# Normalisation of one tile per group moved to GpSimd, with the Vector engine's node-phase order adjusted

A Trainium2 kernel in raw Bass, reviewed for correctness before it was run.

## The reference

~~~python
import numpy as np
import jax
import jax.numpy as jnp
def _softmax(x, axis=-1):
    return jax.nn.softmax(x, axis=axis)
def _gelu(x):
    return jax.nn.gelu(x, approximate=True)
def _silu(x):
    return jax.nn.silu(x)
def _sigmoid(x):
    return jax.nn.sigmoid(x)
def _layernorm(x, axis=-1, eps=1e-05):
    m = jnp.mean(x, axis=axis, keepdims=True)
    v = jnp.var(x, axis=axis, keepdims=True)
    return (x - m) / jnp.sqrt(v + eps)
def _scatter_add(tgt, idx, src, axis=0):
    return tgt.at[idx].add(src)
def _segment_sum(src, seg, n):
    return jax.ops.segment_sum(src, seg, n)
kernel_name = 'mk_gnn_resnorm_d1_gnn_r32_7b1ed2'
def setup_inputs(seed: int=0):
    np.random.seed(seed)
    _w = jnp.asarray
    def _rec_inputs():
        import jax
        import jax.numpy as jnp
        _gk = jax.random.key(seed)
        x = -0.0005121 + 1.001 * jax.random.normal(jax.random.fold_in(_gk, 1), (50000, 160), jnp.float32)
        src = jax.random.randint(jax.random.fold_in(_gk, 2), (50000,), 0, 50000, jnp.int32)
        dst = jax.random.randint(jax.random.fold_in(_gk, 3), (50000,), 0, 50000, jnp.int32)
        _o = jnp.argsort(dst, stable=True)
        src = src[_o]
        dst = dst[_o]
        edge_attr_16 = -0.000191324 + 0.999809 * jax.random.normal(jax.random.fold_in(_gk, 12), (50000, 16), jnp.float32)
        edge_attr_4 = 0.000126197 + 0.999763 * jax.random.normal(jax.random.fold_in(_gk, 13), (50000, 4), jnp.float32)
        node_vec1 = jax.random.uniform(jax.random.fold_in(_gk, 14), (50000, 1), jnp.float32, 0.0, 1)
        return (x, src, dst, edge_attr_16, edge_attr_4, node_vec1)
    x, src, dst, edge_attr_16, edge_attr_4, node_vec1 = _rec_inputs()
    def _L0_gnn_setup():
        import jax, jax.numpy as jnp
        import numpy as np
        N = 625
        E = 10000
        MUL0 = 64
        MUL1 = 32
        FC_IN = 16
        FC_H = 64
        WNUM = 192
        key = jax.random.key(seed)
        ks = jax.random.split(key, 16)
        return {'x': jax.random.normal(ks[0], (N, MUL0 + 3 * MUL1), jnp.float32), 'node_attr': jnp.ones((N, 1), jnp.float32), 'edge_scalars': jax.random.normal(ks[1], (E, FC_IN), jnp.float32), 'edge_attr_sh': jax.random.normal(ks[2], (E, 4), jnp.float32), 'edge_src': jax.random.randint(ks[3], (E,), 0, N), 'edge_dst': jax.random.randint(ks[4], (E,), 0, N), 'Wfc1': jax.random.normal(ks[5], (FC_IN, FC_H), jnp.float32), 'Wfc2': jax.random.normal(ks[6], (FC_H, WNUM), jnp.float32), 'Wsc0': jax.random.normal(ks[7], (MUL0, MUL0), jnp.float32), 'Wsc1': jax.random.normal(ks[8], (MUL1, MUL1), jnp.float32), 'Wl1_0': jax.random.normal(ks[9], (MUL0, MUL0), jnp.float32), 'Wl1_1': jax.random.normal(ks[10], (MUL1, MUL1), jnp.float32), 'Wl2_s': jax.random.normal(ks[11], (MUL0 + MUL1, MUL0), jnp.float32), 'Wl2_v': jax.random.normal(ks[12], (MUL0 + MUL1, MUL1), jnp.float32), 'Wa': 0.1 * jax.random.normal(ks[13], (MUL0 + MUL1, 1), jnp.float32)}
    _L0_gnn_all = _L0_gnn_setup()
    _L0_gnn_in = {k: v for k, v in _L0_gnn_all.items() if k in ('Wfc1', 'Wfc2', 'Wsc0', 'Wsc1', 'Wl1_0', 'Wl1_1', 'Wl2_s', 'Wl2_v', 'Wa')}
    del _L0_gnn_all
    return {'x': x, 'src': src, 'dst': dst, 'edge_attr_16': edge_attr_16, 'edge_attr_4': edge_attr_4, 'node_vec1': node_vec1, 'L0_gnn_Wfc1': _L0_gnn_in['Wfc1'], 'L0_gnn_Wfc2': _L0_gnn_in['Wfc2'], 'L0_gnn_Wsc0': _L0_gnn_in['Wsc0'], 'L0_gnn_Wsc1': _L0_gnn_in['Wsc1'], 'L0_gnn_Wl1_0': _L0_gnn_in['Wl1_0'], 'L0_gnn_Wl1_1': _L0_gnn_in['Wl1_1'], 'L0_gnn_Wl2_s': _L0_gnn_in['Wl2_s'], 'L0_gnn_Wl2_v': _L0_gnn_in['Wl2_v'], 'L0_gnn_Wa': _L0_gnn_in['Wa']}
def reference(x, src, dst, edge_attr_16, edge_attr_4, node_vec1, L0_gnn_Wfc1, L0_gnn_Wfc2, L0_gnn_Wsc0, L0_gnn_Wsc1, L0_gnn_Wl1_0, L0_gnn_Wl1_1, L0_gnn_Wl2_s, L0_gnn_Wl2_v, L0_gnn_Wa):
    import jax
    import jax.numpy as jnp
    def _L0_gnn_ref(x, node_attr, edge_scalars, edge_attr_sh, edge_src, edge_dst, Wfc1, Wfc2, Wsc0, Wsc1, Wl1_0, Wl1_1, Wl2_s, Wl2_v, Wa):
        import jax, jax.numpy as jnp
        import numpy as np
        N = 625
        E = 10000
        MUL0 = 64
        MUL1 = 32
        FC_IN = 16
        FC_H = 64
        WNUM = 192
        n = x.shape[0]
        x0 = x[:, :MUL0]
        x1 = x[:, MUL0:].reshape(n, MUL1, 3)
        a = node_attr
        h = jax.nn.silu(edge_scalars @ (Wfc1 / jnp.sqrt(jnp.float32(FC_IN))))
        w = h @ (Wfc2 / jnp.sqrt(jnp.float32(FC_H)))
        w0 = w[:, :64]
        w1 = w[:, 64:128]
        w2 = w[:, 128:160]
        w3 = w[:, 160:192]
        inv8 = 1.0 / jnp.sqrt(jnp.float32(MUL0))
        inv32 = 1.0 / jnp.sqrt(jnp.float32(MUL1))
        sc = jnp.concatenate([x0 @ Wsc0 * a * inv8, (jnp.einsum('num,uv->nvm', x1, Wsc1) * a[..., None] * inv32).reshape(n, 3 * MUL1)], axis=1)
        f0 = x0 @ Wl1_0 * a * inv8
        f1 = jnp.einsum('num,uv->nvm', x1, Wl1_1) * a[..., None] * inv32
        e0 = f0[edge_src]
        e1 = f1[edge_src]
        sh0 = edge_attr_sh[:, :1]
        sh1 = edge_attr_sh[:, 1:4]
        mid0 = w0 * e0 * sh0
        mid1 = w3 * jnp.einsum('eum,em->eu', e1, sh1) / jnp.sqrt(3.0)
        mid2 = w1[:, :, None] * e0[:, :, None] * sh1[:, None, :]
        mid3 = w2[:, :, None] * e1 * sh0[:, :, None]
        cnt = jnp.clip(jax.ops.segment_sum(jnp.ones(edge_dst.shape, x.dtype), edge_dst, num_segments=n), 1.0)
        def smean(v):
            s = jax.ops.segment_sum(v, edge_dst, num_segments=n)
            return s / cnt.reshape((n,) + (1,) * (v.ndim - 1))
        n0, n1 = (smean(mid0), smean(mid1))
        n2, n3 = (smean(mid2), smean(mid3))
        scal = jnp.concatenate([n0, n1], axis=1)
        vec = jnp.concatenate([n2, n3], axis=1)
        inv96 = 1.0 / jnp.sqrt(jnp.float32(MUL0 + MUL1))
        alpha = scal @ Wa * a * inv96
        out_s = scal @ Wl2_s * a * inv96
        out_v = jnp.einsum('num,uv->nvm', vec, Wl2_v) * a[..., None] * inv96
        conv = jnp.concatenate([out_s, out_v.reshape(n, 3 * MUL1)], axis=1)
        return sc + alpha * conv
    x = _layernorm(x + _L0_gnn_ref(x, node_vec1, edge_attr_16, edge_attr_4, src, dst, L0_gnn_Wfc1, L0_gnn_Wfc2, L0_gnn_Wsc0, L0_gnn_Wsc1, L0_gnn_Wl1_0, L0_gnn_Wl1_1, L0_gnn_Wl2_s, L0_gnn_Wl2_v, L0_gnn_Wa), axis=-1)
    return x
_drawn_inputs = setup_inputs
def setup_inputs(seed=0):
    import zlib
    import numpy as np
    out = dict(_drawn_inputs(seed))
    spreads = {}
    factors = {'edge_attr_16': 8.0,
     'edge_attr_4': 8.0,
     'L0_gnn_Wfc1': 8.0,
     'L0_gnn_Wfc2': 8.0,
     'L0_gnn_Wl1_0': 8.0,
     'L0_gnn_Wl1_1': 8.0,
     'L0_gnn_Wl2_s': 8.0,
     'L0_gnn_Wl2_v': 8.0,
     'L0_gnn_Wa': 8.0}
    for name, (base, spread) in spreads.items():
        noise = np.random.default_rng([zlib.crc32(name.encode()), seed]).standard_normal(out[name].shape)
        drawn = base * np.exp(spread * noise) if base else spread * noise
        out[name] = jnp.asarray(drawn.astype(out[name].dtype))
    for name, factor in factors.items():
        out[name] = (out[name] * factor).astype(out[name].dtype)
    return out
~~~

## The kernel before

This version passed the check below.

Parts that the change does not touch are left out, as marked.

~~~python
from contextlib import ExitStack
from functools import partial
import concourse.bass as bass
from concourse import mybir
P = 128
F32 = mybir.dt.float32
I32 = mybir.dt.int32
ALU = mybir.AluOpType
ACT = mybir.ActivationFunctionType
AX_X = mybir.AxisListType.X
MUL0, MUL1 = 64, 32
VEC = 3 * MUL1
D = MUL0 + VEC
FC_IN, FC_H = 16, 64
HID = MUL0 + MUL1
BLOCK = 8
PAIRS = BLOCK // 2
QUAD = 4
GAT_RING = 4
SHA_RING = 6
AHEAD = 2
CONSTANTS = 14
TABLES = 18
STARTS = 44
FLAG = 56
GROUP = 4
CYCLE = GROUP * P
RING = 4
X_RING = 6
PART = 6
LAST_GROUPS = 4
EPS = 1e-5
XW = 1 + D
G_TURNED = MUL1
G_SPREAD = MUL1 + XW
G_Q = 0, G_SPREAD + MUL0 + 1
G_X1 = G_Q[0] + MUL1, G_Q[1] + MUL1
G_A = G_X1[0] + VEC, G_SPREAD + MUL0
G_X0 = G_A[0] + 1
GW = 2 * (G_X1[1] - G_X1[0])
GATE, CNT, LABEL = 0, 1 + D, 2 + D
SW = 2 + D
AW = 3 + D
RCNT, GRA = SW, SW + 1
LAB, RSTD = GRA + 1, GRA + 1 + 6
HALF = 64
WP = 60
WC_ROWS = 3
WINDOW = WC_ROWS * WP
Y_A = MUL1
Y_C = Y_A + 1 + D
YW = Y_C + 1 + MUL0
W_H = 0
W_W = W_H + 2 * P
W_E0 = W_W + 2 * P
W_E1 = W_E0 + P
W_YA = W_E1 + P
W_Y1 = W_YA + MUL1 + 1 + MUL0
W_SA = W_Y1 + VEC + 1 + MUL0
W_SB = W_SA + P
WC = W_SB + P
LAST = D - P
def gnn_kernel(nc, turned, spread, x_g, src_t, dst_t, dst_rows, sh_t, ea_t, weights, out):
    NP = turned.shape[0]
    T = src_t.shape[1]
    NB = T // BLOCK
    NQ = T // 2
    NS = T // QUAD
    NG = NP // (P * GROUP)
    NT = NP // P
    EP = T * P
    BASE = EP + WINDOW
    ROWS = NP + P
    EARLY = -(-RING * GROUP * WINDOW // (BLOCK * P))
    FILL = max(f for f in range(1, 9) if ROWS // P % f == 0)
    CH = 4
# ... lines 77 to 80 left out
    rows = nc.dram_tensor("rows", [BASE + ROWS, AW], F32, kind="Internal").ap()
    starts_dram = nc.dram_tensor("starts_dram", [CH * P], F32, kind="Internal").ap()
    with ExitStack() as ctx:
        def sb(name, shape, dt=F32):
            return ctx.enter_context(nc.sbuf_tensor(name, shape, dt))
        def sem(name):
            return ctx.enter_context(nc.semaphore(name))
        ps = ctx.enter_context(nc.psum_tensor("ps", [P, 8, 512], F32))
# ... lines 89 to 259 left out
        g_added = sem("g_added")
        x_in = [sem(f"x_in{n}") for n in range(X_RING)]
        win_in = [sem(f"win_in{b}") for b in range(RING)]
        xa_ready = sem("xa_ready")
        hot_ready = sem("hot_ready")
        agg_done = sem("agg_done")
        agg_ready = sem("agg_ready")
        xt_ready = sem("xt_ready")
        xt_out = sem("xt_out")
        sc_ready = sem("sc_ready")
        cnt_ready = sem("cnt_ready")
        rcnt_ready = sem("rcnt_ready")
        ra_ready = sem("ra_ready")
        gra_ready = sem("gra_ready")
        coef_ready = sem("coef_ready")
        pre_ready = sem("pre_ready")
        res_ready = sem("res_ready")
        stats_ready = sem("stats_ready")
        std_ready = sem("std_ready")
        lab_ready = sem("lab_ready")
        rstd_ps_ready = sem("rstd_ps_ready")
        rstd_ready = sem("rstd_ready")
        shift_ready = sem("shift_ready")
        fin_ready = sem("fin_ready")
        last_fin_ready = sem("last_fin_ready")
        stored = [sem(f"stored{b}") for b in range(2)]
        block = ctx.enter_context(nc.Block())
        def edge_steps(step, between={}):
            for d in range(NS + 3):
                step(d)
                if d in between:
                    between[d]()
        def alive(d, behind):
            return 0 <= d - behind < NS
        def node_steps(engine, step):
            for g in range(NG + 8):
                step(g // RING, g % RING)
        def group_alive(i, b, behind):
            return not isinstance(i, int) or 0 <= RING * i + b - behind < NG
        def group_has(i, b, behind):
            return not isinstance(i, int) or RING * i + b - behind >= 0
        def groups(i, b, behind=0):
            return RING * i + (b - behind + 1)
        def side(h):
            return slice(h * HALF, h * HALF + WP)
        def block_rows(ap, first):
            return ap[bass.ds(first * P, P), :]
        @block.sync
        def _(sp):
# ... lines 309 to 362 left out
            def load_windows(i, b):
# ... lines 364 to 368 left out
                if group_has(i, b, RING):
                    sp.wait_ge(agg_done, groups(i, b, RING))
                for k in (0, 2, 1, 3):
                    first = firsts[k]
# ... lines 373 to 421 left out
            n = NG // 2 - 2
            sp.wait_ge(fin_ready, NG - 3)
            sp.wait_ge(last_fin_ready, 1)
            sp.dma_start(block_rows(out, n),
                         fin[:, 2 * (n % 2):2 * (n % 2) + 2].rearrange("p g k w -> p (g k w)")
                         ).then_inc(stored[n % 2], 16)
            n, half = NG // 2 - 1, GROUP * D
            for g in range(2):
                sp.wait_ge(fin_ready, NG - 2 + g)
                sp.wait_ge(last_fin_ready, 1 + g)
                sp.dma_start(block_rows(out, n)[:, g * half:(g + 1) * half],
                             fin[:, 2 * (n % 2) + g].rearrange("p k w -> p (k w)")
                             ).then_inc(stored[n % 2], 16)
            for h in range(2):
                sp.wait_ge(stored[h], 16 * ((NG // 2 + 1 - h) // 2 + (h == n % 2)))
        @block.gpsimd
        def _(pool):
            nc.gpsimd.memset(ident[:], 0.0).then_inc(consts_set, 1)
            nc.gpsimd.memset(msg[:, :, CNT], 1.0).then_inc(consts_ready, 1)
            nc.gpsimd.memset(ones[:], 1.0).then_inc(consts_ready, 1)
            nc.gpsimd.memset(eps[:], EPS).then_inc(consts_ready, 1)
            pool.wait_ge(consts_set, 1)
            nc.gpsimd.affine_select(out=ident[:], in_=ident[:], compare_op=ALU.not_equal, fill=1.0,
                                    base=0, pattern=[[-1, P]], channel_multiplier=1
                                    ).then_inc(consts_ready, 1)
            pool.wait_ge(srcs_in, 16)
            def more_constants():
                for ap, pattern, base, mult in (
                        (columns[:].rearrange("p k e -> p (k e)"), [[1, 2 * P]], 0, 0),
                        (bound[:], [[P * P, CH]], 0, P),
                        (node_base[:], [[P, NT]], BASE, 0),
                        (g_label[:], [[1, ROWS // P]], 0, ROWS // P),
                        (g_spare[:], [[0, 1]], NP, 1)):
                    nc.gpsimd.iota(ap.bitcast(I32), pattern=pattern, base=base,
                                   channel_multiplier=mult).then_inc(iotas_set, 1)
                pool.wait_ge(iotas_set, 5)
                nc.gpsimd.iota(columns[HALF:P].rearrange("p k e -> p (k e)").bitcast(I32),
                               pattern=[[1, 2 * P]], base=2 * P,
                               channel_multiplier=0).then_inc(iotas_set, 1)
                pool.wait_ge(iotas_set, 6)
                nc.gpsimd.memset(pads[:], 0.0).then_inc(pads_set, 1)
                nc.gpsimd.memset(later_mask[:], 1.0).then_inc(pads_set, 1)
                nc.gpsimd.memset(win[:, :, :, :, LABEL], -1.0).then_inc(pads_set, 1)
                pool.wait_ge(pads_set, 3)
                nc.gpsimd.memset(pads[:, :, LABEL], -1.0).then_inc(pads_ready, 1)
                nc.gpsimd.affine_select(out=later_mask[:], in_=later_mask[:],
                                        compare_op=ALU.is_gt, fill=0.0, base=0,
                                        pattern=[[1, P]], channel_multiplier=-1
                                        ).then_inc(mask_ready, 1)
            def step(d):
                if not alive(d, 0):
                    return
                if d == 2 * BLOCK // QUAD:
                    pool.wait_ge(more_srcs_in, 16)
                for k in range(2):
                    slot = d % GAT_RING * 2 + k
                    if d >= GAT_RING:
                        pool.wait_ge(t_ready, 2 * (d - GAT_RING) + k + 1)
                    pool.sem_inc(gather_go, 1)
                    for t, of, first in ((0, turned, G_TURNED), (1, spread, G_SPREAD)):
                        tile = QUAD * d + 2 * k + t
                        pool.indirect_dma_start(
                            out=gat[:, slot, first:first + of.shape[1]], out_offset=None, in_=of,
                            in_offset=bass.IndirectOffsetOnAxis(ap=srcs[:, tile:tile + 1], axis=0)
                        ).then_inc(gathered[2 * slot + t], 16)
            def find_windows():
                pool.wait_ge(at_tile_i_ready, 1)
                for c in range(CH):
                    pool.indirect_dma_start(
                        out=picked[:, c, :], out_offset=None,
                        in_=dst_rows.rearrange("(t p) -> t p", p=P),
                        in_offset=bass.IndirectOffsetOnAxis(ap=at_tile_i[:, c:c + 1], axis=0)
                    ).then_inc(picked_in, 16)
            edge_steps(step, {CONSTANTS: more_constants, STARTS - 6: find_windows})
            pool.wait_ge(prepared, 1)
            with pool.If(pool.value_load(general_i[0:1, 0:1], min_val=0, max_val=1) != 0):
                with pool.Fori(0, T) as t:
                    pool.wait_ge(g_sum_ready, t + 1)
                    pool.wait_ge(g_row_ready, t + 1)
                    pool.sem_inc(g_scatter_go, 1)
                    pool.indirect_dma_start(
                        out=rows, out_offset=bass.IndirectOffsetOnAxis(ap=g_row[:, 0:1], axis=0),
                        in_=g_sum[:], in_offset=None, compute_op=ALU.add).then_inc(g_added, 16)
            def step(i, b):
                b0, b3 = b % 2, (b - 3) % 2
                if group_alive(i, b, 0):
                    n = (RING * i + b) % X_RING
                    pool.wait_ge(x_in[n], 16 * ((RING * i + b) // X_RING + 1))
                    if group_has(i, b, 2):
                        pool.wait_ge(xt_ready, groups(i, b, 2))
                    nc.gpsimd.tensor_tensor(
                        xa[:, b0, GROUP, :].rearrange("p (k w) -> p k w", k=GROUP),
                        xin[:, n, :, 1 + P:XW],
                        xin[:, n, :, 0:1].broadcast_to([P, GROUP, LAST]), ALU.mult)
                    nc.gpsimd.tensor_tensor(
                        xa[:, b0, 0:GROUP, :], xin[:, n, :, 1:1 + P],
                        xin[:, n, :, 0:1].broadcast_to([P, GROUP, P]), ALU.mult
                    ).then_inc(xa_ready, 1)
                if group_alive(i, b, 3):
                    slot = (b - 3) % RING
                    pool.wait_ge(agg_ready, groups(i, b, 3))
                    pool.wait_ge(pre_ready, groups(i, b, 3))
                    if group_has(i, b, 3 + RING):
                        pool.wait_ge(fin_ready, groups(i, b, 3 + RING))
                    nc.gpsimd.tensor_tensor(res[:, slot], agg[:, b3], pre[:, b3], ALU.add
                                            ).then_inc(res_ready, 1)
            node_steps(pool, step)
        @block.tensor
        def _(pe):
            pe.wait_ge(weights_in, 32)
            pe.wait_ge(consts_ready, 4)
            def first_layer(q):
                if q >= 1:
                    pe.wait_ge(h_out, 2 * q)
                    pe.wait_ge(t_out, 2 * q)
                if q % 2 == 0 and q // 2 >= 2 and (q // 2 - 2) % PART == 0:
                    pe.wait_ge(features_in[(q // 2 - 2) // PART], 16)
                for k in range(2):
                    half = slice(k * 4 * FC_IN, (k + 1) * 4 * FC_IN)
                    w = W_H + q % 2 * P
                    nc.tensor.matmul(h_ps[:, k], wt[half, w:w + P], eas[half, q // 2, :],
                                     start=True, stop=True)
            def turn(q, k):
                pe.wait_ge(q_ready, q + 1)
                slot = q % GAT_RING * 2 + k
                nc.tensor.transpose(t_ps[:, k, 0, :], gat[:, slot, G_X0:G_X0 + P], ident[:])
                for t in range(2):
                    last = nc.tensor.transpose(t_ps[:, k, 1 + t, :],
                                               gat[:, slot, G_Q[t]:G_Q[t] + P], ident[:])
                last.then_inc(t_ready, 1)
            def weigh(q):
# ... lines 553 to 625 left out
            def step(i, b):
                if group_alive(i, b, 0):
                    if group_has(i, b, 1):
                        pe.wait_ge(xt_out, groups(i, b, 1))
                    pe.wait_ge(xa_ready, groups(i, b))
                    for k in range(GROUP + 1):
                        last = nc.tensor.transpose(xt_ps[:, k, :], xa[:, b % 2, k, :], ident[:])
                    last.then_inc(xt_ready, 1)
                if group_alive(i, b, 1):
                    b1 = (b - 1) % 2
                    pe.wait_ge(hot_ready, groups(i, b, 1))
                    if group_has(i, b, 3):
                        pe.wait_ge(agg_ready, groups(i, b, 3))
                    for k in range(2):
                        for c in range(WC_ROWS):
# ... lines 641 to 645 left out
                    last.then_inc(agg_done, 1)
                    pe.wait_ge(xt_out, groups(i, b, 1))
                    if group_has(i, b, 2):
                        pe.wait_ge(pre_ready, groups(i, b, 2))
                    for k in range(GROUP):
                        nc.tensor.matmul(sca_ps[:, k, :], xt[:, b1, k, :],
# ... lines 652 to 660 left out
        def _(act):
            act.wait_ge(consts_ready, 4)
            nc.scalar.activation(std[:, 0, 0:1], eps[:], ACT.Silu).then_inc(table_ready, 1)
            def take_turned(q, k):
                p, b = 2 * q + k, q % 2
                act.wait_ge(t_ready, p + 1)
                if q >= 2:
                    act.wait_ge(w_ready, q - 1)
                    act.wait_ge(e_ready, q - 1)
                nc.scalar.activation(h_sb[:, b, k, :], h_ps[:, k], ACT.Silu,
                                     scale=FC_IN ** -0.5).then_inc(h_out, 1)
                nc.scalar.activation(t_sb[:, b, :, k, :], t_ps[:, k], ACT.Copy).then_inc(t_out, 1)
            def take_second(q, k):
                p = 2 * q + k
                for t in range(2):
                    act.wait_ge(y_ready[t], p + 1)
                    if p >= 2:
                        act.wait_ge(msg_ready[t], p - 1)
                    nc.scalar.activation(z[:, k, t, 0:1 + MUL0], y_ps[k][:, t, Y_C:YW],
                                         ACT.Copy).then_inc(zc_ready[t], 1)
            def step(d):
# ... lines 682 to 686 left out
                if alive(d, 1):
                    q = d - 1
                    act.wait_ge(e_ready, q + 1)
                    for t in range(2):
                        if q >= 1:
                            act.wait_ge(mid_ready[t], q)
                        nc.scalar.activation(e_sb[:, t, :], e_ps[:, t], ACT.Copy
                                             ).then_inc(e_out[t], 1)
            edge_steps(step)
            def take_std(g):
                past = g % RING
                act.wait_ge(stats_ready, g + 1)
                if g >= RING:
                    act.wait_ge(rstd_ready, g + 1 - RING)
                else:
                    act.wait_ge(table_ready, 1)
                nc.scalar.activation(std[:, past], stats[:, past, :, 2], ACT.Sqrt,
                                     scale=1.0 / D, bias=eps[:, 0:1]).then_inc(std_ready, 1)
            def normalise(g, tiles):
                past = g % RING
                act.wait_ge(shift_ready, g + 1)
                if g >= RING:
                    act.wait_ge(stored[past // 2], 16 * (g // RING))
                for k in range(tiles):
                    last = nc.scalar.activation(fin[:, past, k, :], res[:, past, k, :],
                                                ACT.Identity, bias=shift[:, past, k:k + 1],
                                                scale=rstd[:, past, k:k + 1])
                last.then_inc(fin_ready, 1)
            def step(i, b):
                b0, old = b % 2, RING * i + b - 5
                if 0 <= old <= NG - LAST_GROUPS:
                    take_std(old)
                if old == NG - LAST_GROUPS:
                    take_std(old + 1)
                if group_alive(i, b, 0):
                    act.wait_ge(xt_ready, groups(i, b))
                    if group_has(i, b, 2):
                        act.wait_ge(sc_ready, groups(i, b, 2))
                    nc.scalar.activation(xt[:, b0, 0:GROUP].rearrange("p k e -> p (k e)"),
                                         ps[:, 0, :], ACT.Copy)
                    nc.scalar.activation(xt[:, b0, GROUP], xt_ps[:, GROUP, :], ACT.Copy
                                         ).then_inc(xt_out, 1)
                if group_alive(i, b, 2):
                    act.wait_ge(coef_ready, groups(i, b, 2))
                    if group_has(i, b, 4):
                        act.wait_ge(res_ready, groups(i, b, 4))
                    for k in range(GROUP):
                        last = nc.scalar.activation(agg[:, b0, k, :], agg_ps[b0][:, k, 1:1 + D],
                                                    ACT.Copy, scale=coef[:, b0, k:k + 1])
                    last.then_inc(agg_ready, 1)
                if group_alive(i, b, 2) and group_alive(i, b, 2 - X_RING):
                    g = RING * i + b - 2
                    act.wait_ge(pre_ready, g + 1)
                    act.wait_ge(ra_ready, g + 1)
                    act.dma_start(xin[:, g % X_RING].rearrange("p k w -> p (k w)"),
                                  block_rows(x_g, g + X_RING)).then_inc(x_in[g % X_RING], 16)
                if b % 2 == 1 and 1 <= old <= NG - LAST_GROUPS:
                    act.wait_ge(fin_ready, old)
                    n = (old - 2) // 2
                    act.dma_start(block_rows(out, n),
                                  fin[:, 2 * (n % 2):2 * (n % 2) + 2].rearrange(
                                      "p g k w -> p (g k w)")).then_inc(stored[n % 2], 16)
                if 0 <= old < NG - LAST_GROUPS:
                    normalise(old, GROUP)
                elif old == NG - LAST_GROUPS:
                    take_std(old + 2)
                    normalise(old, GROUP)
                    normalise(old + 2, GROUP)
                    take_std(old + 3)
                    normalise(old + 3, GROUP // 2)
            node_steps(act, step)
        @block.vector
        def _(dve):
            dve.wait_ge(tables_in, 16)
            dve.wait_ge(consts_ready, 4)
            def slots(q):
                return slice(q % GAT_RING * 2, q % GAT_RING * 2 + 2)
            def prepare(q):
                ring = q % SHA_RING
                if q == 2 * BLOCK // QUAD:
                    dve.wait_ge(sh_rest_in, 16)
                for n in range(QUAD):
                    dve.wait_ge(gathered[q % GAT_RING * QUAD + n], 16 * (q // GAT_RING + 1))
                if q >= SHA_RING:
                    dve.wait_ge(msg_ready[1], 2 * (q - SHA_RING) + 2)
                step = G_A[1] - G_A[0]
                a = gat[:, slots(q), G_A[0]:G_A[0] + 2 * step].rearrange(
                    "p k (t w) -> p k t w", t=2)[:, :, :, 0:1]
                nc.vector.tensor_tensor(
                    sha[:, ring].rearrange("p (k t) m -> p k t m", t=2),
                    shs[:, QUAD * q:QUAD * (q + 1), :].rearrange("p (k t) m -> p k t m", t=2),
                    a.broadcast_to([P, 2, 2, 4]), ALU.mult).then_inc(sha_ready, 1)
                tiles = gat[:, slots(q), :].rearrange("p k (t w) -> p (k t) w", t=2)
                if q >= 1:
                    dve.wait_ge(q_ready, q)
                dve.wait_ge(sha_ready, q + 1)
                nc.vector.tensor_tensor(
                    qprod[:],
                    tiles[:, :, G_X1[0]:G_X1[0] + VEC].rearrange("p t (m u) -> p t m u", m=3),
                    sha[:, ring, :, 1:4].unsqueeze(3).broadcast_to([P, QUAD, 3, MUL1]),
                    ALU.mult).then_inc(qprod_ready, 1)
                dve.wait_ge(qprod_ready, q + 1)
                nc.vector.tensor_reduce(tiles[:, :, G_Q[0]:G_Q[0] + MUL1],
                                        qprod[:].rearrange("p t m u -> p t u m"), AX_X,
                                        ALU.add).then_inc(q_ready, 1)
            def multiply(q, t):
                dve.wait_ge(w_ready, q + 1)
# ... lines 794 to 796 left out
                nc.vector.tensor_tensor(
                    mid[:, q % 2, t].rearrange("p c k e -> p (c k e)"), w_ps[:, t], e_sb[:, t],
                    ALU.mult).then_inc(mid_ready[t], 1)
            def label(q):
                half = slice(q % 2 * QUAD, (q % 2 + 1) * QUAD)
# ... lines 802 to 805 left out
            def finish(q, k):
                p, ring, y = 2 * q + k, q % SHA_RING, y_ps[k]
                for t in range(2):
# ... lines 809 to 812 left out
                    nc.vector.tensor_tensor(
                        z[:, k, t, 1 + MUL0:].rearrange("p (m v) -> p m v", m=3),
                        y[:, t, 0:MUL1].unsqueeze(1).broadcast_to([P, 3, MUL1]),
                        sha[:, ring, n, 1:4].unsqueeze(2).broadcast_to([P, 3, MUL1]),
                        ALU.mult).then_inc(zb_ready[t], 1)
                    dve.wait_ge(zb_ready[t], p + 1)
                    nc.vector.scalar_tensor_tensor(
                        out=msg[:, q % 2 * QUAD + n, 0:1 + D], in0=y[:, t, Y_A:Y_C],
                        scalar=sha[:, ring, n, 0:1], in1=z[:, k, t, :],
                        op0=ALU.mult, op1=ALU.add).then_inc(msg_ready[t], 1)
            def step(d):
                if alive(d, 2):
# ... lines 825 to 980 left out
            nc.vector.tensor_scalar(wy[:, 0:W_Y1 - W_YA], wt[:, W_YA:W_Y1], inv_fc * inv8 * inv96,
                                    None, ALU.mult).then_inc(wy_ready, 1)
            nc.vector.tensor_scalar(wy[0:MUL1, W_Y1 - W_YA:W_SA - W_YA], wt[0:MUL1, W_Y1:W_SA],
                                    inv_fc * inv32 * inv96 * 3 ** -0.5, None,
                                    ALU.mult).then_inc(wy_ready, 1)
            for m in range(3):
                part = slice((m + 1) * MUL1, (m + 2) * MUL1)
                nc.vector.tensor_scalar(wy[part, W_Y1 - W_YA:W_SA - W_YA], wt[part, W_Y1:W_SA],
                                        inv_fc * inv32 * inv96, None,
                                        ALU.mult).then_inc(wy_ready, 1)
            nc.vector.tensor_scalar(wy[0:MUL0, W_SA - W_YA:W_SB - W_YA], wt[0:MUL0, W_SA:W_SB],
                                    inv8, None, ALU.mult).then_inc(wy_ready, 1)
            nc.vector.tensor_scalar(wy[MUL0:P, W_SA - W_YA:W_SB - W_YA], wt[MUL0:P, W_SA:W_SB],
                                    inv32, None, ALU.mult).then_inc(wy_ready, 1)
            nc.vector.tensor_scalar(wy[:, W_SB - W_YA:WC - W_YA], wt[:, W_SB:WC], inv32,
                                    None, ALU.mult).then_inc(wy_ready, 1)
            dve.wait_ge(dsts_in, 16)
            nc.vector.tensor_scalar(dsts_i[:], dsts_i[:], CYCLE - 1, None, ALU.bitwise_and
# ... lines 999 to 1006 left out
            with dve.If(dve.value_load(general_i[0:1, 0:1], min_val=0, max_val=1) != 0):
                dve.wait_ge(mask_ready, 1)
                dve.wait_ge(zeros_set, 2)
                with dve.Fori(0, T) as t:
# ... lines 1011 to 1017 left out
                    dve.wait_ge(g_same_ready, t + 1)
                    nc.vector.tensor_tensor(g_junk[:], g_same[:], later_mask[:], ALU.mult
                                            ).then_inc(g_later_ready, 1)
                    dve.wait_ge(g_later_ready, t + 1)
                    nc.vector.tensor_reduce(g_later[:], g_junk[:], AX_X, ALU.max
                                            ).then_inc(g_moved_ready, 1)
                    dve.wait_ge(g_moved_ready, t + 1)
                    dve.wait_ge(g_spare_ready, t + 1)
                    nc.vector.tensor_scalar(g_moved[:], g_moved[:], g_later[:, 0:1],
                                            float(BASE), ALU.mult, ALU.add
                                            ).then_inc(g_offset_ready, 1)
                    dve.wait_ge(g_offset_ready, t + 1)
                    nc.vector.tensor_tensor(g_row[:], g_moved[:], g_node[:], ALU.add
                                            ).then_inc(g_row_ready, 1)
                    dve.wait_ge(g_summed, t + 1)
                    nc.vector.tensor_copy(g_sum[:, 0:SW], g_ps).then_inc(g_sum_ready, 1)
            def take_stats(b, c):
                return nc.vector.bn_stats(
                    stats[:, b, 2 * c:2 * c + 2, :].rearrange("p k n -> p (k n)"),
                    res[:, b, 2 * c:2 * c + 2, :].rearrange("p k w -> p w k"))
            def finish_last():
                def whole_stats(g):
                    dve.wait_ge(res_ready, g + 1)
                    dve.wait_ge(shift_ready, g + 1 - RING)
                    take_stats(g % RING, 0)
                    take_stats(g % RING, 1).then_inc(stats_ready, 1)
                def take_shift(g):
                    past = g % RING
                    dve.wait_ge(std_ready, g + 1)
                    dve.wait_ge(fin_ready, g + 1 - RING)
                    nc.vector.reciprocal(rstd[:, past], std[:, past]).then_inc(rstd_ready, 1)
                    dve.wait_ge(rstd_ready, g + 1)
                    nc.vector.scalar_tensor_tensor(
                        out=shift[:, past], in0=stats[:, past, :, 1], scalar=-1.0,
                        in1=rstd[:, past], op0=ALU.mult, op1=ALU.mult
                    ).then_inc(shift_ready, 1)
                def normalise(g, first):
                    past = g % RING
                    dve.wait_ge(shift_ready, g + 1)
                    dve.wait_ge(stored[past // 2], 16 * (g // RING))
                    for k in range(first, GROUP):
                        last = nc.vector.tensor_scalar(
                            fin[:, past, k, :], res[:, past, k, :], rstd[:, past, k:k + 1],
                            shift[:, past, k:k + 1], ALU.mult, ALU.add)
                    last.then_inc(last_fin_ready, 1)
                whole_stats(NG - 2)
                take_shift(NG - 3)
                normalise(NG - 3, 0)
                take_shift(NG - 2)
                whole_stats(NG - 1)
                take_shift(NG - 1)
                normalise(NG - 1, GROUP // 2)
            def step(i, b):
                b0, past = b % 2, (b - 5) % RING
                if RING * i + b == NG + 2:
                    finish_last()
                    return
                moving = group_alive(i, b, 0)
                adding = group_alive(i, b, 2)
                measuring = group_alive(i, b, 4) and RING * i + b - 4 < NG - 2
                scaling = group_alive(i, b, 5) and RING * i + b - 5 < NG - 3
                nodes = (RING * i + b - 2) % X_RING
                g = groups(i, b, 2)
                lab_ps = agg_ps[b0][:, 0, LAB:LAB + 2 * WC_ROWS].rearrange("p (k c) -> p k c", k=2)
                if adding:
                    dve.wait_ge(agg_done, g)
                    nc.vector.tensor_scalar(cnt[:, b0], agg_ps[b0][:, :, CNT], 1.0, None,
                                            ALU.max).then_inc(cnt_ready, 1)
                if moving:
                    dve.wait_ge(win_in[b], 16 * GROUP * (i + 1))
                    nc.vector.tensor_copy(lab_ps, win[:, b, :, :, LABEL]).then_inc(lab_ready, 1)
                if adding:
                    dve.wait_ge(cnt_ready, g)
                    nc.vector.reciprocal(agg_ps[b0][:, :, RCNT], cnt[:, b0]
                                         ).then_inc(rcnt_ready, 1)
                if moving:
                    dve.wait_ge(lab_ready, groups(i, b))
                    nc.vector.tensor_tensor(
                        hot[:, b0],
                        columns[:].unsqueeze(2).broadcast_to([P, 2, WC_ROWS, P]),
                        lab_ps.unsqueeze(3).broadcast_to([P, 2, WC_ROWS, P]),
                        ALU.is_equal).then_inc(hot_ready, 1)
                if adding:
                    dve.wait_ge(rcnt_ready, g)
                    nc.vector.tensor_tensor(ra[:, b0], agg_ps[b0][:, :, RCNT], xin[:, nodes, :, 0],
                                            ALU.mult).then_inc(ra_ready, 1)
                    dve.wait_ge(sc_ready, g)
                    if group_has(i, b, 4):
                        dve.wait_ge(res_ready, groups(i, b, 4))
                    for sc, n, w in ((sca_ps, 0, P), (scb_ps, P, LAST)):
                        last = nc.vector.tensor_tensor(
                            pre[:, b0, :, n:n + w], sc, xin[:, nodes, :, 1 + n:1 + n + w],
                            ALU.add)
                    last.then_inc(pre_ready, 1)
                    dve.wait_ge(ra_ready, g)
                    nc.vector.tensor_tensor(agg_ps[b0][:, :, GRA], agg_ps[b0][:, :, GATE],
                                            ra[:, b0], ALU.mult).then_inc(gra_ready, 1)
                if measuring:
                    dve.wait_ge(res_ready, groups(i, b, 4))
                    if group_has(i, b, 4 + RING):
                        dve.wait_ge(shift_ready, groups(i, b, 4 + RING))
                    take_stats(b, 0)
                if scaling:
                    dve.wait_ge(std_ready, groups(i, b, 5))
                    if group_has(i, b, 5 + RING):
                        dve.wait_ge(fin_ready, groups(i, b, 5 + RING))
                    nc.vector.reciprocal(agg_ps[b0][:, :, RSTD], std[:, past]
                                         ).then_inc(rstd_ps_ready, 1)
                    nc.vector.reciprocal(rstd[:, past], std[:, past]).then_inc(rstd_ready, 1)
                if measuring:
                    take_stats(b, 1).then_inc(stats_ready, 1)
                if scaling:
                    dve.wait_ge(rstd_ps_ready, groups(i, b, 5))
                    dve.wait_ge(rstd_ready, groups(i, b, 5))
                    nc.vector.scalar_tensor_tensor(
                        out=shift[:, past], in0=stats[:, past, :, 1], scalar=-1.0,
                        in1=agg_ps[b0][:, :, RSTD], op0=ALU.mult, op1=ALU.mult
                    ).then_inc(shift_ready, 1)
                if adding:
                    dve.wait_ge(gra_ready, g)
                    nc.vector.tensor_tensor(coef[:, b0], agg_ps[b0][:, :, GRA], ra[:, b0],
                                            ALU.mult).then_inc(coef_ready, 1)
            dve.wait_ge(pads_ready, 1)
            node_steps(dve, step)
def pack_weights(np, Wfc1, Wfc2, Wsc0, Wsc1, Wl1_0, Wl1_1, Wl2_s, Wl2_v, Wa):
    w = np.zeros((P, WC), np.float32)
    for k in range(2):
        for q in range(2):
            for s in range(2):
                row = ((k * 2 + q) * 2 + s) * FC_IN
                col = W_H + q * P + s * FC_H
                w[row:row + FC_IN, col:col + FC_H] = Wfc1
    for s in range(2):
        half = slice(s * MUL0, (s + 1) * MUL0)
        rows = slice(s * FC_H, (s + 1) * FC_H)
        w[rows, W_W:W_W + P] = Wfc2[:, 0:P]
        col = W_W + P
        w[rows, col:col + MUL1] = Wfc2[:, P + MUL1:]
        for m in range(3):
            w[rows, col + (m + 1) * MUL1:col + (m + 2) * MUL1] = Wfc2[:, P:P + MUL1]
        for c in range(2):
            w[half, W_E0 + c * MUL0:W_E0 + (c + 1) * MUL0] = Wl1_0
    w[MUL0:P, W_YA:W_YA + MUL1] = Wl2_v[:MUL0]
    w[0:MUL0, W_YA + MUL1] = Wa[:MUL0, 0]
    w[0:MUL0, W_YA + MUL1 + 1:W_Y1] = Wl2_s[:MUL0]
    for m in range(3):
# ... lines 1164 to 1183 left out
def kernel(x, src, dst, edge_attr_16, edge_attr_4, node_vec1, **weights):
# ... lines 1185 to 1190 left out
    N, E = x.shape[0], src.shape[0]
    NP = (N // (2 * GROUP * P) + 1) * 2 * GROUP * P
    T = -(-E // (BLOCK * P)) * BLOCK
    EP = T * P
# ... lines 1195 to 1219 left out
    args = [nc.dram_tensor(name, v.shape, mybir.dt.from_np(v.dtype), kind="ExternalInput").ap()
            for name, v in arrays.items()]
    out = nc.dram_tensor("out", (NP // (2 * GROUP), 2 * GROUP * D), F32, kind="ExternalOutput").ap()
# ... lines 1223 to 1226 left out
~~~

## The change

The change takes load off the Scalar engine in the node phase. GpSimd now normalises the fourth tile of each group as `res * rstd + shift`, and the Scalar engine keeps the other three. A new semaphore, `fourth_ready`, guards the reuse of `res`, `rstd`, `shift` and `fin` and the output stores. The Vector engine also produces `coef` earlier in its step, so that the Scalar engine can start scaling the aggregate sooner.

~~~diff
--- before.py
+++ after.py
@@ -280,8 +280,9 @@
         rstd_ps_ready = sem("rstd_ps_ready")
         rstd_ready = sem("rstd_ready")
         shift_ready = sem("shift_ready")
         fin_ready = sem("fin_ready")
+        fourth_ready = sem("fourth_ready")
         last_fin_ready = sem("last_fin_ready")
         stored = [sem(f"stored{b}") for b in range(2)]
         block = ctx.enter_context(nc.Block())
         def edge_steps(step, between={}):
@@ -522,10 +523,20 @@
                     pool.wait_ge(agg_ready, groups(i, b, 3))
                     pool.wait_ge(pre_ready, groups(i, b, 3))
                     if group_has(i, b, 3 + RING):
                         pool.wait_ge(fin_ready, groups(i, b, 3 + RING))
+                        pool.wait_ge(fourth_ready, groups(i, b, 3 + RING))
                     nc.gpsimd.tensor_tensor(res[:, slot], agg[:, b3], pre[:, b3], ALU.add
                                             ).then_inc(res_ready, 1)
+                old = RING * i + b - 5
+                if 0 <= old < NG - LAST_GROUPS:
+                    past, k = old % RING, GROUP - 1
+                    pool.wait_ge(shift_ready, old + 1)
+                    if old >= RING:
+                        pool.wait_ge(stored[past // 2], 16 * (old // RING))
+                    nc.gpsimd.tensor_scalar(fin[:, past, k, :], res[:, past, k, :],
+                                            rstd[:, past, k:k + 1], shift[:, past, k:k + 1],
+                                            ALU.mult, ALU.add).then_inc(fourth_ready, 1)
             node_steps(pool, step)
         @block.tensor
         def _(pe):
             pe.wait_ge(weights_in, 32)
@@ -741,14 +752,15 @@
                     act.dma_start(xin[:, g % X_RING].rearrange("p k w -> p (k w)"),
                                   block_rows(x_g, g + X_RING)).then_inc(x_in[g % X_RING], 16)
                 if b % 2 == 1 and 1 <= old <= NG - LAST_GROUPS:
                     act.wait_ge(fin_ready, old)
+                    act.wait_ge(fourth_ready, old)
                     n = (old - 2) // 2
                     act.dma_start(block_rows(out, n),
                                   fin[:, 2 * (n % 2):2 * (n % 2) + 2].rearrange(
                                       "p g k w -> p (g k w)")).then_inc(stored[n % 2], 16)
                 if 0 <= old < NG - LAST_GROUPS:
-                    normalise(old, GROUP)
+                    normalise(old, GROUP - 1)
                 elif old == NG - LAST_GROUPS:
                     take_std(old + 2)
                     normalise(old, GROUP)
                     normalise(old + 2, GROUP)
@@ -1044,8 +1056,9 @@
                 def take_shift(g):
                     past = g % RING
                     dve.wait_ge(std_ready, g + 1)
                     dve.wait_ge(fin_ready, g + 1 - RING)
+                    dve.wait_ge(fourth_ready, g + 1 - RING)
                     nc.vector.reciprocal(rstd[:, past], std[:, past]).then_inc(rstd_ready, 1)
                     dve.wait_ge(rstd_ready, g + 1)
                     nc.vector.scalar_tensor_tensor(
                         out=shift[:, past], in0=stats[:, past, :, 1], scalar=-1.0,
@@ -1116,12 +1129,17 @@
                     dve.wait_ge(res_ready, groups(i, b, 4))
                     if group_has(i, b, 4 + RING):
                         dve.wait_ge(shift_ready, groups(i, b, 4 + RING))
                     take_stats(b, 0)
+                if adding:
+                    dve.wait_ge(gra_ready, g)
+                    nc.vector.tensor_tensor(coef[:, b0], agg_ps[b0][:, :, GRA], ra[:, b0],
+                                            ALU.mult).then_inc(coef_ready, 1)
                 if scaling:
                     dve.wait_ge(std_ready, groups(i, b, 5))
                     if group_has(i, b, 5 + RING):
                         dve.wait_ge(fin_ready, groups(i, b, 5 + RING))
+                        dve.wait_ge(fourth_ready, groups(i, b, 5 + RING))
                     nc.vector.reciprocal(agg_ps[b0][:, :, RSTD], std[:, past]
                                          ).then_inc(rstd_ps_ready, 1)
                     nc.vector.reciprocal(rstd[:, past], std[:, past]).then_inc(rstd_ready, 1)
                 if measuring:
@@ -1132,12 +1150,8 @@
                     nc.vector.scalar_tensor_tensor(
                         out=shift[:, past], in0=stats[:, past, :, 1], scalar=-1.0,
                         in1=agg_ps[b0][:, :, RSTD], op0=ALU.mult, op1=ALU.mult
                     ).then_inc(shift_ready, 1)
-                if adding:
-                    dve.wait_ge(gra_ready, g)
-                    nc.vector.tensor_tensor(coef[:, b0], agg_ps[b0][:, :, GRA], ra[:, b0],
-                                            ALU.mult).then_inc(coef_ready, 1)
             dve.wait_ge(pads_ready, 1)
             node_steps(dve, step)
 def pack_weights(np, Wfc1, Wfc2, Wsc0, Wsc1, Wl1_0, Wl1_1, Wl2_s, Wl2_v, Wa):
     w = np.zeros((P, WC), np.float32)
~~~

## The check

The check is the build for the chip, then a run in the instruction-level simulator with its race detector on. The run must end, and the outputs must be finite and agree with the reference within bounds. The ways it can end:

A. it passes
B. a data race: two accesses to the same memory (SBUF, PSUM or DRAM) that nothing orders, a PSUM bank conflict among them
C. a semaphore race: a wait that different increments can meet, or an increment or clear that is not ordered with a wait and can change what the wait sees
D. deadlock or hang: instructions wait on each other for ever, whether the build finds the cycle, the simulator stops, or the run times out
E. NaN or inf turns up in an output or on the way
F. wrong values: finite, but they differ from the reference by more than the check allows
G. a read of memory that was never written or still holds another tile's data, or an access out of bounds
H. the build refuses the kernel: no space, an operand or instruction that the hardware rules do not allow, or a check of the builder such as low-precision accumulation
I. the chip stops the program with an error

## The review, before the run

Sizes: N = 50000 gives NP = 50176 and NG = 98. A step has number s = RING*i + b. GpSimd handles group `old = s - 5` for old 0..93, so `fourth_ready` ends at 94.

**Counts of `fourth_ready`.**
- GpSimd's wait before writing `res` is `groups(i, b, 3 + RING)` = s-6, at most 94 at s = 100. Its own earlier steps have supplied s-5 increments by then, capped at 94.
- The Scalar engine's store waits for `old`, which is even and at most 94.
- The Vector engine's scaling wait is s-8, at most 91.
- `take_shift` waits for 92, 93 and 94.
- No wait exceeds 94, and only GpSimd increments the semaphore.

**`fin`.** The Scalar engine writes tiles 0..2 and GpSimd writes tile 3. The store waits on both `fin_ready` and `fourth_ready`. Before reuse, both writers wait `stored[past // 2]` at `16 * (old // RING)`. The next store on that semaphore cannot be issued until both are done. Group 94 (Scalar) and group 95 (Vector) wait for the 23 stores of odd n, which were issued after GpSimd's tiles. Safe.

**`res`.** GpSimd reads a slot it wrote itself. `shift_ready` implies `res_ready` through the statistics, so the read is ordered. The overwrite four groups later waits for `fin_ready` and `fourth_ready`. Safe.

**`rstd`, `shift`.** The reads follow `shift_ready`, which the Vector engine raises only after waiting for `rstd_ready`. Overwrites wait for `fourth_ready` of the group four earlier, in the loop and in `take_shift`. Safe.

**Deadlock.** GpSimd's tail at step s needs the Vector engine's step s. That step needs the tensor engine's step s-1, the `take_std` at the head of the Scalar step s, and GpSimd's `res` of step s-1. GpSimd's `xa` for step s comes before its new wait. The Scalar store needs GpSimd's tail of s-1. Every one of these edges goes back to an earlier step or an earlier place in the same step, so they close no cycle.

**Numerics, operands.** The formula matches the Vector engine's own `normalise`, in fp32, from SBUF only. The two pointer scalars share a dtype. GpSimd touches no PSUM here.

**The moved `coef`, which deserves the least trust.** `coef_ready` was the Vector engine's last increment of a step, so it also handed over the PSUM banks of `agg_ps[b0]`. The owners were the tensor engine until `agg_done`, then Vector until `coef_ready`, then Scalar until `agg_ready`. The labels, RCNT, GRA and RSTD columns all lived inside the Vector window.

Now `coef_ready` fires before two Vector accesses to the same `agg_ps[b0]`:
- the write `nc.vector.reciprocal(agg_ps[b0][:, :, RSTD], std[:, past])`;
- the read `in1=agg_ps[b0][:, :, RSTD]` for `shift`.

On `coef_ready` the Scalar engine starts four activations reading `agg_ps[b0][:, k, 1:1 + D]`, with the same b0 in the same step. Its only waits there are `coef_ready` and `res_ready` of group s-4. Neither covers the RSTD accesses.

The bytes do not overlap: the Scalar engine reads columns 1..160, and RSTD is 170. The definition of `agg_ps` is not shown. Still, column 170 of tile k lies beside that tile's columns 1..160, and two tiles of at least 171 columns fit a 512-column bank. They almost surely share a bank on all 128 partitions.

The Trainium skill's page "PSUM — Partial Sum Buffer" says two engines on one bank and quadrant collide even at different columns, and asks for guarding by bank.

This arises at every s from 5 to 99, where scaling and adding are both active. If the Scalar engine is already waiting on `coef_ready`, its roughly microsecond of reads covers the reciprocal. `finish_last` keeps its reciprocal in SBUF `rstd`, so nothing there conflicts.

The tensor engine's next write to that bank is ordered, because its `xa_ready` at s+1 follows GpSimd's wait on `shift_ready`. Nothing similar protects the Scalar reads.

The remaining doubt is whether the detector works by bank or only by byte.

Chances: A 17%, B 74%, C 2%, D 2%, E 0.5%, F 1%, G 0.5%, H 2%, I 1%.

Forecast: B

## The result

The version failed with a data race.

~~~text
PsumBankConflict: PSUM bank conflict (core 0): Activation READ(ps) and the earlier DVE WRITE(ps) both use PSUM bank 6, partitions 0-31, and nothing orders them: the earlier instruction is DVE instruction #1462 and engine Activation is only synchronized with DVE instructions through #1461. Two engines may not access one 2048-byte PSUM bank within the same 32-partition quadrant at the same time, reads included and whether or not their bytes overlap (here partitions 0-127 on DVE and 0-127 on Activation): the bank is one single-ported RAM per partition and the hardware does not arbitrate. On trn2 the NEFF runs to completion and NRT reports TRAINIUM_NC_ERROR_TYPE_PSUM_COLLISION (NRT_EXEC_COMPLETED_WITH_ERR, code 1004), a colliding read can return corrupted data and a colliding Activation or DVE write is mostly dropped; measured for every pairing of a PE write, an Activation read or write and a DVE read or write in one block, clean across quadrants and across banks. Order the two with a semaphore wait, or put them on different banks. (neuron-cc's scheduler fences such pairs, in a pass concourse does not run; Tile serializes the accesses to each PSUM bank.)
Prior Instruction I-22484 : DVE Reciprocal wait:S[std_ready]>=1 out=[dt.float32@ps_set+3242:[[4096, 128], [256, 4]]] in=[dt.float32@std_set:[[16, 128], [1, 4]]]  update:S[rstd_ps_ready]++1
Current Instruction I-16146 : ACT Activation wait:S[res_ready]>=2 out=[dt.float32@agg_set+640:[[1280, 128], [1, 160]]] in=[dt.float32@ps_set+3073:[[4096, 128], [1, 160]], 0, dt.float32@coef_set+4:[[8, 128], [1, 1]], 0] func=ActivationFunctionType.Copy 
~~~

## The repair

A later version passed the same check. Against the failing version:

~~~diff
--- before.py
+++ after.py
@@ -719,38 +719,36 @@
                 if g >= RING:
                     act.wait_ge(stored[past // 2], 16 * (g // RING))
                 for k in range(tiles):
                     last = nc.scalar.activation(fin[:, past, k, :], res[:, past, k, :],
                                                 ACT.Identity, bias=shift[:, past, k:k + 1],
                                                 scale=rstd[:, past, k:k + 1])
                 last.then_inc(fin_ready, 1)
             def step(i, b):
                 b0, old = b % 2, RING * i + b - 5
-                if 0 <= old <= NG - LAST_GROUPS:
-                    take_std(old)
-                if old == NG - LAST_GROUPS:
-                    take_std(old + 1)
                 if group_alive(i, b, 0):
                     act.wait_ge(xt_ready, groups(i, b))
                     if group_has(i, b, 2):
                         act.wait_ge(sc_ready, groups(i, b, 2))
                     nc.scalar.activation(xt[:, b0, 0:GROUP].rearrange("p k e -> p (k e)"),
                                          ps[:, 0, :], ACT.Copy)
                     nc.scalar.activation(xt[:, b0, GROUP], xt_ps[:, GROUP, :], ACT.Copy
                                          ).then_inc(xt_out, 1)
                 if group_alive(i, b, 2):
                     act.wait_ge(coef_ready, groups(i, b, 2))
                     if group_has(i, b, 4):
                         act.wait_ge(res_ready, groups(i, b, 4))
                     for k in range(GROUP):
                         last = nc.scalar.activation(agg[:, b0, k, :], agg_ps[b0][:, k, 1:1 + D],
                                                     ACT.Copy, scale=coef[:, b0, k:k + 1])
                     last.then_inc(agg_ready, 1)
+                if 0 <= old + 1 <= NG - LAST_GROUPS + 1:
+                    take_std(old + 1)
                 if group_alive(i, b, 2) and group_alive(i, b, 2 - X_RING):
                     g = RING * i + b - 2
                     act.wait_ge(pre_ready, g + 1)
                     act.wait_ge(ra_ready, g + 1)
                     act.dma_start(xin[:, g % X_RING].rearrange("p k w -> p (k w)"),
                                   block_rows(x_g, g + X_RING)).then_inc(x_in[g % X_RING], 16)
                 if b % 2 == 1 and 1 <= old <= NG - LAST_GROUPS:
                     act.wait_ge(fin_ready, old)
                     act.wait_ge(fourth_ready, old)
@@ -1108,55 +1106,55 @@
                     nc.vector.tensor_tensor(
                         hot[:, b0],
                         columns[:].unsqueeze(2).broadcast_to([P, 2, WC_ROWS, P]),
                         lab_ps.unsqueeze(3).broadcast_to([P, 2, WC_ROWS, P]),
                         ALU.is_equal).then_inc(hot_ready, 1)
                 if adding:
                     dve.wait_ge(rcnt_ready, g)
                     nc.vector.tensor_tensor(ra[:, b0], agg_ps[b0][:, :, RCNT], xin[:, nodes, :, 0],
                                             ALU.mult).then_inc(ra_ready, 1)
+                if scaling:
+                    dve.wait_ge(std_ready, groups(i, b, 5))
+                    if group_has(i, b, 5 + RING):
+                        dve.wait_ge(fin_ready, groups(i, b, 5 + RING))
+                        dve.wait_ge(fourth_ready, groups(i, b, 5 + RING))
+                    nc.vector.reciprocal(agg_ps[b0][:, :, RSTD], std[:, past]
+                                         ).then_inc(rstd_ps_ready, 1)
+                    nc.vector.reciprocal(rstd[:, past], std[:, past]).then_inc(rstd_ready, 1)
+                if adding:
+                    dve.wait_ge(ra_ready, g)
+                    nc.vector.tensor_tensor(agg_ps[b0][:, :, GRA], agg_ps[b0][:, :, GATE],
+                                            ra[:, b0], ALU.mult).then_inc(gra_ready, 1)
                     dve.wait_ge(sc_ready, g)
                     if group_has(i, b, 4):
                         dve.wait_ge(res_ready, groups(i, b, 4))
                     for sc, n, w in ((sca_ps, 0, P), (scb_ps, P, LAST)):
                         last = nc.vector.tensor_tensor(
                             pre[:, b0, :, n:n + w], sc, xin[:, nodes, :, 1 + n:1 + n + w],
                             ALU.add)
                     last.then_inc(pre_ready, 1)
-                    dve.wait_ge(ra_ready, g)
-                    nc.vector.tensor_tensor(agg_ps[b0][:, :, GRA], agg_ps[b0][:, :, GATE],
-                                            ra[:, b0], ALU.mult).then_inc(gra_ready, 1)
-                if measuring:
-                    dve.wait_ge(res_ready, groups(i, b, 4))
-                    if group_has(i, b, 4 + RING):
-                        dve.wait_ge(shift_ready, groups(i, b, 4 + RING))
-                    take_stats(b, 0)
-                if adding:
-                    dve.wait_ge(gra_ready, g)
-                    nc.vector.tensor_tensor(coef[:, b0], agg_ps[b0][:, :, GRA], ra[:, b0],
-                                            ALU.mult).then_inc(coef_ready, 1)
-                if scaling:
-                    dve.wait_ge(std_ready, groups(i, b, 5))
-                    if group_has(i, b, 5 + RING):
-                        dve.wait_ge(fin_ready, groups(i, b, 5 + RING))
-                        dve.wait_ge(fourth_ready, groups(i, b, 5 + RING))
-                    nc.vector.reciprocal(agg_ps[b0][:, :, RSTD], std[:, past]
-                                         ).then_inc(rstd_ps_ready, 1)
-                    nc.vector.reciprocal(rstd[:, past], std[:, past]).then_inc(rstd_ready, 1)
-                if measuring:
-                    take_stats(b, 1).then_inc(stats_ready, 1)
                 if scaling:
                     dve.wait_ge(rstd_ps_ready, groups(i, b, 5))
                     dve.wait_ge(rstd_ready, groups(i, b, 5))
                     nc.vector.scalar_tensor_tensor(
                         out=shift[:, past], in0=stats[:, past, :, 1], scalar=-1.0,
                         in1=agg_ps[b0][:, :, RSTD], op0=ALU.mult, op1=ALU.mult
                     ).then_inc(shift_ready, 1)
+                if adding:
+                    dve.wait_ge(gra_ready, g)
+                    nc.vector.tensor_tensor(coef[:, b0], agg_ps[b0][:, :, GRA], ra[:, b0],
+                                            ALU.mult).then_inc(coef_ready, 1)
+                if measuring:
+                    dve.wait_ge(res_ready, groups(i, b, 4))
+                    if group_has(i, b, 4 + RING):
+                        dve.wait_ge(shift_ready, groups(i, b, 4 + RING))
+                    take_stats(b, 0)
+                    take_stats(b, 1).then_inc(stats_ready, 1)
             dve.wait_ge(pads_ready, 1)
             node_steps(dve, step)
 def pack_weights(np, Wfc1, Wfc2, Wsc0, Wsc1, Wl1_0, Wl1_1, Wl2_s, Wl2_v, Wa):
     w = np.zeros((P, WC), np.float32)
     for k in range(2):
         for q in range(2):
             for s in range(2):
                 row = ((k * 2 + q) * 2 + s) * FC_IN
                 col = W_H + q * P + s * FC_H
~~~

## Which parts matter

Each of these was run through the same check:

- only the part of the repair at lines 728 to 731 (from `if 0 <= old <= NG - LAST_GROUPS:`) of the failing version: deadlocked ("DeadlockException: Deadlock detected! / simulate(): machine quiescent with 22 timeline(s) still parked — deadlock: /   core 0 I-10863: parked on DeviceAcquire { device: Engine { engine: PE, component: WAIT_STAGE }, role: OTHER, parts: DeviceParts { mask: 65535, mode: 0 } }")
- only the part of the repair at lines 748 to 748 (from `if group_alive(i, b, 2) and group_alive(i, b, 2 - X_RING):`) of the failing version: failed with a data race ("RaceCondition: Single-core race (core 0) / WRITE(std) without proper synchronization with prior op WRITE(std) which is Activation instruction #1006, but this WRITE is only synchronized with Activation instructions through #994. / Prior Instruction I-16136 : ACT Activation wait:S[table_ready]>=1 out=[dt.float32@std_set:[[16, 128], [1, 4]]] in=[dt.float32@stats_set+2:[[48, 128], [3, 4]], dt.float32@eps_set:[[1, 128], [1, 1]], 0.00625, 0] func=ActivationFunctionType.Sqrt  update:S[std_ready]++1")
- only the part of the repair at lines 1117 to 1117 (from `dve.wait_ge(sc_ready, g)`) of the failing version: failed with a data race ("RaceCondition: Single-core race (core 0) / WRITE(ps) without proper synchronization with prior op WRITE(ps) which is DVE instruction #1428, but this WRITE is only synchronized with DVE instructions through #1427. / Prior Instruction I-22419 : DVE TensorTensor wait:S[ra_ready]>=1 out=[dt.float32@ps_set+1187:[[4096, 128], [256, 4]]] in=[dt.float32@ps_set+1024:[[4096, 128], [256, 4]], dt.float32@ra_set:[[8, 128], [1, 4]]] op=AluOpType.mult  update:S[gra_ready]++1")
- only the part of the repair at lines 1125 to 1146 (from `dve.wait_ge(ra_ready, g)`) of the failing version: deadlocked ("DeadlockException: Deadlock detected! / simulate(): machine quiescent with 49 timeline(s) still parked — deadlock: /   core 0 I-10786: parked on DeviceAcquire { device: Engine { engine: PE, component: WAIT_STAGE }, role: OTHER, parts: DeviceParts { mask: 65535, mode: 0 } }")
- only the part of the repair at lines 1154 to 1154 (from `dve.wait_ge(pads_ready, 1)`) of the failing version: failed with a data race ("RaceCondition: Single-core race (core 0) / WRITE(coef) without proper synchronization with prior op WRITE(coef) which is DVE instruction #1431, but this WRITE is only synchronized with DVE instructions through #1430. / Prior Instruction I-22424 : DVE TensorTensor wait:S[gra_ready]>=1 out=[dt.float32@coef_set:[[8, 128], [1, 4]]] in=[dt.float32@ps_set+1187:[[4096, 128], [256, 4]], dt.float32@ra_set:[[8, 128], [1, 4]]] op=AluOpType.mult  update:S[coef_ready]++1")
- the repair without its part at lines 728 to 731 (from `if 0 <= old <= NG - LAST_GROUPS:`) of the failing version: failed with a data race ("RaceCondition: Single-core race (core 0) / WRITE(std) without proper synchronization with prior op WRITE(std) which is Activation instruction #1006, but this WRITE is only synchronized with Activation instructions through #994. / Prior Instruction I-16136 : ACT Activation wait:S[table_ready]>=1 out=[dt.float32@std_set:[[16, 128], [1, 4]]] in=[dt.float32@stats_set+2:[[48, 128], [3, 4]], dt.float32@eps_set:[[1, 128], [1, 1]], 0.00625, 0] func=ActivationFunctionType.Sqrt  update:S[std_ready]++1")

## Why

**The fault.** The change moved the `coef` multiply, with `.then_inc(coef_ready, 1)`, from the end of the Vector engine's step to a place before the scaling block. Until then `coef_ready` followed every Vector access to `agg_ps[b0]` in that step. After the move, two accesses come later in code order:

- `nc.vector.reciprocal(agg_ps[b0][:, :, RSTD], std[:, past])`, a write;
- `in1=agg_ps[b0][:, :, RSTD]` in the `shift` instruction, a read.

In the same step the Scalar engine waits for `coef_ready` (and `res_ready` of an older group) and then reads `agg_ps[b0][:, k, 1:1 + D]`.

**The message, counted out.**

- The prior instruction waits `std_ready` >= 1. `groups(i, b, 5)` is s-4, so s = 5, the first scaling step.
- The current instruction waits `res_ready` >= 2. `groups(i, b, 4)` is s-3, so again s = 5. Its output `agg_set+640` is slot 1, which matches b0 = 1.
- The write starts at 3242 = 3072 + 170, and RSTD is 170. The read starts at 3073 = 3072 + 1.
- A bank is 512 fp32, so 3242 and 3073 both lie in bank 6. The tile stride is 256, so two tiles share each bank.
- The Scalar engine is synchronised through #1461 and the reciprocal is #1462. The Vector instruction just before the reciprocal in code order is the `coef` multiply.

The bytes are disjoint. The conflict is over the bank.

**The cure.** In the Vector step the repair puts both reciprocals before the GRA multiply, and the `shift` instruction before the `coef` multiply. `coef_ready` is then again raised after the last Vector access to `agg_ps[b0]`, so the Scalar engine's existing wait covers the RSTD write and read. This orders the accesses; it does not merely hide them from the checker. The statistics, now after `coef`, touch only `res` and `stats`.

**What the partial runs show.** The repair moves blocks, so half of a move either duplicates or drops an instruction.

- Lines 1117 alone repeat the GRA multiply: the reported race is on its column, 1187 = 1024 + 163.
- Lines 1154 alone repeat the `coef` multiply: race on `coef`.
- Lines 748 alone, and the repair without 728 to 731, run `take_std` twice for a group: race on `std`.
- Lines 728 to 731 alone drop the early `take_std`. At step 5 the Vector engine waits for `std_ready`. The Scalar engine reaches `normalise` and waits for `shift_ready`, which Vector raises only after that wait. The remaining `take_std` calls come much later in Scalar's code. The run deadlocked.
- Lines 1125 to 1146 alone delete the only `coef_ready` increment, for which the Scalar engine waits from step 2. The run deadlocked.

None of these isolates a minimal cure. The Vector lines together, without the Scalar changes, were not run. By reading, they suffice: `take_std(old)` at the head of Scalar step s needs nothing from Vector later than the statistics of step s-1, and the extra `take_std(old + 1)` at step 99 needs those of Vector step 99, which do not wait for it. The `take_std` move therefore looks like scheduling and has no bearing on the bank conflict. The smallest repair by reading is to put the `coef` block back at the end of the step, as in the version that passed (not run with the GpSimd changes).

The GpSimd tile and `fourth_ready` stay in the passing version almost unchanged, so they were not the fault.

**Not settled.** The run stopped at the first conflict. By reading, the `shift` read of RSTD was equally unordered against the Scalar reads. At PE step 98 there is no `xa_ready` wait, and none of the waits printed there orders its write of `agg_ps[1]` after Vector step 97's RSTD accesses. Lines 641 to 645 are left out, and neither point was run.

## On a chip

Yes, if the two accesses overlap in time: the Trainium skill's page "PSUM — Partial Sum Buffer" reports that a ScalarE access and a VectorE access to one bank and quadrant raise PSUM_COLLISION even at disjoint columns, the run ending with status 1004. The same page found colliding reads returning wrong data, so `agg` could be corrupted, while a write that met only a read landed intact. How often they would overlap here is not shown.

## The review in hindsight

The forecast was right, and the deciding step was to treat `coef_ready` as the handover of a whole PSUM bank: "`coef_ready` fires before two Vector accesses to the same `agg_ps[b0]`". The review named the exact reciprocal, placed column 170 beside the read columns 1..160, and gave step 5 as the first case, which the message confirms. It also cleared the new semaphore `fourth_ready`, which the passing version keeps.

One supporting claim was too broad: "The tensor engine's next write to that bank is ordered, because its `xa_ready` at s+1 follows GpSimd's wait on `shift_ready`." That wait sits under `if group_alive(i, b, 0):`, so with NG = 98 it is absent at PE step 98, while `group_alive(i, b, 1)` still lets PE write the bank. Vector step 97 still scales and uses the same slot. Trying the last trip would have shown that this safety argument runs out there. The failing run stopped long before that step, and the forecast did not depend on it.

## What to carry to other kernels

When an increment moves earlier within an engine's step, list every access that now falls after it, and ask which of them the old position was silently covering. For PSUM, make that list by bank and quadrant rather than by column: unordered accesses by two engines to disjoint columns of one bank and quadrant still conflict, reads included. When a repair moves blocks, judge it whole; half a move duplicates or drops an instruction and can fail for its own reason.
